# A change to a kernel

A Trainium2 kernel in raw Bass. Each change is traced through the code before it is run; then its result is given, and at the end why.

## The inputs

From the reference program:

~~~python
kernel_name = 'mk_gnn_resnorm_d2_gnn_r8_1fa59f'
~~~

The reference program's inputs, by name, type and shape:

~~~text
x: float32 [6250, 128]
src: int32 [100000]
dst: int32 [100000]
edge_attr_128: float32 [100000, 128]
edge_weight: float32 [100000]
L0_gnn_W1: float32 [128, 128]
L0_gnn_b1: float32 [128]
L0_gnn_W2: float32 [128, 128]
L0_gnn_b2: float32 [128]
L1_gnn_fc_w: float32 [128, 128]
L1_gnn_fc_r_w: float32 [128, 128]
L1_gnn_attn_w: float32 [1, 384]
L1_gnn_loop_w: float32 [128, 128]
~~~

## The kernel

This version passes the check below. Parts that the changes do not touch are left out, as marked.

~~~python
import concourse.bass as bass
from concourse import mybir
from contextlib import ExitStack
FP32 = mybir.dt.float32
BF16 = mybir.dt.bfloat16
I32 = mybir.dt.int32
ALU = mybir.AluOpType
ACT = mybir.ActivationFunctionType
AX = mybir.AxisListType
N, E, D = 6250, 100000, 128
P = 128
W = 128
GT = 8
T = -(-E // P)
G = -(-T // GT)
TC = G * GT
EB = -(-T // P)
FT = E // P
FR = E - FT * P
NB = -(-N // P)
NP = NB * P
NLAST = N - (NB - 1) * P
XW = D + 4
BW = 512
NK = -(-NP // BW)
MARGIN = (W - GT) // 2
R = 21
R0 = 20
NS = 4
NR = 4
ND = 16
NJ = 6
CH = [4] * 23 + [2, 2, 2]
HALO = 3 * P
DOFF = 2 * P
DLEN = DOFF + TC * P + 2 * P
FAR = float(1 << 20)
BIG = 1.0e30
EPS = 1.0e-5
SLOPE = 0.01
assert sum(CH) == G and TC - T < GT
def base(t):
    return min(max(GT * t - MARGIN, 0), NP - W)
def tiles(q):
    return range(q * GT, min((q + 1) * GT, T))
def pieces(t):
    b, out = base(t), []
    for k in range(b // BW, (b + W - 1) // BW + 1):
        lo, hi = max(b, k * BW), min(b + W, (k + 1) * BW)
        out.append((k, lo - k * BW, hi - k * BW, lo - b))
    return out
def blocks(k):
    return range(k * BW // P, min((k + 1) * BW // P, NB))
FIRST = [min(t for t in range(T) if any(p[0] == k for p in pieces(t))) for k in range(NK)]
LAST = [max(t for t in range(T) if any(p[0] == k for p in pieces(t))) for k in range(NK)]
CLOSE = [t // GT for t in LAST]
TURN = [q - 3 for q in CLOSE]
CHUNK = [sum(CH[:c]) for c in range(len(CH) + 1)]
STARTS = {CHUNK[c]: c for c in range(1, len(CH))}
NF = 8
assert all(CHUNK[c + NF] - CHUNK[c] >= R for c in range(len(CH) - NF))
def chunk_of(q):
    return next(c for c in range(len(CH)) if q < CHUNK[c + 1])
def turned_with(q):
    c = chunk_of(q)
    return c + 1 if q + 1 == CHUNK[c + 1] and c + 1 < len(CH) else c
def build(nc, x, src, dst, edge_attr, edge_weight, W1, b1, W2, b2, fc_w, fc_r_w, attn_w, loop_w, out):
    ctx = ExitStack()
    with ctx:
        def sb(name, shape, dt=FP32):
            return ctx.enter_context(nc.sbuf_tensor(name, shape, dt))
        def sem(name):
            return ctx.enter_context(nc.semaphore(name))
        def scratch(name, shape, dt=FP32):
            return nc.dram_tensor(name, shape, dt).ap()
        x1_d = scratch("x1_d", (NP, D))
        h1_d = scratch("h1_d", (NP, D))
        x2_d = scratch("x2_d", (NP, XW))
        lo_d = scratch("lo_d", (2 * P * P,), BF16)
        dpad_d = scratch("dpad_d", (DLEN,), I32)
        iota_i = sb("iota_i", [P, P], I32)
        pidx_i = sb("pidx_i", [P, 1], I32)
        iota = sb("iota", [P, P])
        iota_h = sb("iota_h", [P, P], BF16)
        pidx = sb("pidx", [P, 1])
        ident = sb("ident", [P, P])
        ones = sb("ones", [P, P])
        zero_h = sb("zero_h", [P, BW], BF16)
        epsc = sb("epsc", [P, 1])
        flag = sb("flag", [1, 1], I32)
        odd = sb("odd", [P, 4])
        ring = sb("ring", [P, R, GT, XW])
        rows = sb("rows", [P, NB, XW])
        SR = sb("SR", [P, NS + NR, GT, W])
        S, rh = SR[:, 0:NS], SR[:, NS:NS + NR]
        SH = SR[:, :, :, :].rearrange("p s t w -> p (s t w)").bitcast(BF16).rearrange("p (s t w) -> p s t w", s=ND, t=GT)
        srcC = sb("srcC", [P, TC], I32)
        rankC = sb("rankC", [P, TC])
        ewC = sb("ewC", [P, TC])
# ... lines 100 to 105 left out
        U = sb("U", [P, 4700])
# ... lines 107 to 140 left out
        b1B = sb("b1B", [P, D])
        b2B = sb("b2B", [P, D])
        bst = sb("bst", [P, 5, 6])
        mv = sb("mv", [P, 5, 2])
        sd = sb("sd", [P, 5])
        rs = sb("rs", [P, 5])
        setup = ring[:, R - 7:R].rearrange("p s t d -> p (s t d)")
        lanes = [setup[:, k * EB * P:(k + 1) * EB * P].rearrange("p (b t) -> p b t", t=P) for k in range(5)]
        srcR, dstR = lanes[0].bitcast(I32), lanes[1].bitcast(I32)
        ewR, srcF, dstF = lanes[2:5]
        baseT = setup[:, 5 * EB * P:5 * EB * P + TC]
        baseI = setup[:, 5 * EB * P + TC:5 * EB * P + 2 * TC].bitcast(I32)
        tmpC = setup[:, 5 * EB * P + 2 * TC:5 * EB * P + 3 * TC]
        loI = baseI[:, 0:2 * P].rearrange("p (b t) -> p b t", b=2)
        raw = ring[:, R - 8].rearrange("p t d -> p (t d)")
        fcw, fcrw, lw, a0B, a1B, a2B = (raw[:, k * D:(k + 1) * D] for k in range(6))
        aw3 = raw[0:3, 6 * D:7 * D]
        padI = ring[0:1, R - 9].rearrange("p t d -> p (t d)").bitcast(I32)
        flat = ring[:, :, :, :].rearrange("p s t d -> p (s t d)")
        wideA, wideB, wideC = (flat[:, k * NP:(k + 1) * NP] for k in range(3))
        wideD = rows[:, :, :].rearrange("p b d -> p (b d)")[:, 0:NP]
        wring = ring[:, 18]
        dstC, fC = cols[:, 0:TC], cols[:, TC:2 * TC]
        baseWi, baseW = U[:, 0:TC].bitcast(I32), U[:, TC:2 * TC]
        dcol, wcol, Wm = U[:, 1600:1600 + GT], U[:, 1608:1608 + GT], U[:, 1616:1617]
        stageW = U[:, 1624:1624 + GT].bitcast(I32)
        wred, wdiag, wden = U[:, 1664:1664 + P], U[:, 1792:1792 + 2 * P], U[:, 2048:2048 + NB]
        wtmp = U[:, 2112:2112 + 3 * NB].rearrange("p (k b) -> p k b", k=3)
        wx, wpre, wout, wxT = U[:, 2304:2304 + XW], Lb[:, 0, 0:D], Lb[:, 1, 0:D], Lb[:, 2, 0:D]
        ps = [ctx.enter_context(nc.psum_tensor(f"ps{k}", [P, BW], FP32)) for k in range(8)]
        sems = {}
        def s(name):
            if name not in sems:
                sems[name] = sem(name)
            return sems[name]
        gathered = [sem(f"gathered{j}") for j in range(R)]
        rh_loaded = [sem(f"rh_loaded{j}") for j in range(NR)]
        xres_loaded = [sem(f"xres_loaded{j}") for j in range(2)]
        lo_loaded = [sem(f"lo_loaded{j}") for j in range(2)]
        drows_loaded = [sem(f"drows_loaded{j}") for j in range(2)]
        first_landed = [sem(f"first_landed{j}") for j in range(NF)]
        block = ctx.enter_context(nc.Block())
        def landed(gg):
            return sum(16 * (len(tiles(g % G)) - (g >= 2 * G and g - 2 * G in STARTS)) for g in range(gg % R, gg + 1, R))
        def first_turns(c):
            return 16 * len(range(c, 0, -NF))
        def rh_turns(d):
            return 16 * (d // NR + 1) + 16 * sum(1 for e in range(d + 1) if e % G == G - 1 and e % NR == d % NR)
        def closed(p, k):
            return p * G + CLOSE[k] + 1
        def any_wide(eng):
            eng.wait_ge(s("flag_made"), 1)
            return eng.If(eng.value_load(flag[0:1, 0:1], min_val=0, max_val=1) != 0)
        def ecols(g):
            return bass.ds(g * GT, GT)
        @block.sync
        def _(sp):
            sp.wait_ge(s("pads_set"), 4)
            def load_rows(dram, tile, loaded, first):
                for b in range(first, EB - 1):
                    sp.dma_start(tile[:, b, :], dram[b * P * P:(b + 1) * P * P].rearrange("(t p) -> t p", p=P)).then_inc(loaded, 16)
                last = FT - (EB - 1) * P
                sp.dma_start(tile[0:last, EB - 1, :], dram[(EB - 1) * P * P:FT * P].rearrange("(t p) -> t p", p=P)).then_inc(loaded, 16)
                sp.dma_start(tile[last:last + 1, EB - 1, 0:FR], dram[FT * P:E].rearrange("(a n) -> a n", a=1)).then_inc(loaded, 16)
            sp.dma_start(srcR[:, 0, :], src[0:P * P].rearrange("(t p) -> t p", p=P)).then_inc(s("src0_loaded"), 16)
            load_rows(dst, dstR, s("dst_loaded"), 0)
            load_rows(edge_weight, ewR, s("ew_loaded"), 0)
            load_rows(src, srcR, s("src_loaded"), 1)
            for dram, tile in ((W1, w1), (W2, w2), (fc_w, fcw), (fc_r_w, fcrw), (loop_w, lw)):
                sp.dma_start(tile[:, :], dram[:, :]).then_inc(s("weights_loaded"), 16)
            sp.dma_start(aw3, attn_w.rearrange("a (k d) -> (a k) d", k=3)).then_inc(s("weights_loaded"), 16)
            for dram, tile in ((b1, b1B), (b2, b2B)):
                sp.dma_start(tile[:, :], dram.rearrange("(a d) -> a d", a=1).broadcast_to([P, D])).then_inc(s("weights_loaded"), 16)
            for b in range(0, NB - 1, 8):
                sp.dma_start(rows[:, b:b + 8, 0:D], x[b * P:(b + 8) * P, :].rearrange("(b p) d -> p b d", p=P)).then_inc(s("x_loaded"), 16)
            sp.dma_start(rows[0:NLAST, NB - 1, 0:D], x[(NB - 1) * P:N, :]).then_inc(s("x_loaded"), 16)
            sp.wait_ge(s("lo_made"), 1)
            sp.dma_start(lo_d.rearrange("(b t p) -> t b p", t=P, p=P), loH[:, :, :]).then_inc(s("lo_stored"), 16)
            sp.dma_start(dpad_d[DOFF:DOFF + E].rearrange("(p j) -> p j", p=125), dst.rearrange("(p j) -> p j", p=125)).then_inc(s("dpad_stored"), 16)
            sp.wait_ge(s("constants_set"), 1)
            sp.dma_start(dpad_d[0:DOFF].rearrange("(a n) -> a n", a=1), padI[:, 0:DOFF]).then_inc(s("dpad_stored"), 16)
            sp.dma_start(dpad_d[DOFF + E:DLEN].rearrange("(a n) -> a n", a=1), padI[:, DOFF:DOFF + DLEN - DOFF - E]).then_inc(s("dpad_stored"), 16)
            def load_rh(q, slot):
                n = min(GT, FT - q * GT)
                if n < GT:
                    sp.dma_start(rh[0:FR, slot, n, :], edge_attr[FT * P:E, :]).then_inc(rh_loaded[slot], 16)
                sp.dma_start(rh[:, slot, 0:n, :], edge_attr[q * GT * P:(q * GT + n) * P, :].rearrange("(t p) d -> p t d", p=P)
                             ).then_inc(rh_loaded[slot], 16)
            def load_lo(q):
                sp.dma_start(loB[:, q % 2, :], lo_d[q * GT * P:(q + 1) * GT * P].rearrange("(a n) -> a n", a=1).broadcast_to([P, GT * P])
                             ).then_inc(lo_loaded[q % 2], 16)
# ... lines 232 to 247 left out
            def load_xres(k):
                if k >= 2:
                    sp.wait_ge(s("residual_added"), k - 1)
                b0, b1_ = blocks(k)[0], blocks(k)[-1] + 1
                if b1_ * P <= N:
                    sp.dma_start(xres[:, k % 2, 0:b1_ - b0, :], x[b0 * P:b1_ * P, :].rearrange("(b p) d -> p b d", p=P)).then_inc(xres_loaded[k % 2], 16)
                else:
                    sp.dma_start(xres[0:NLAST, k % 2, 0, :], x[b0 * P:N, :]).then_inc(xres_loaded[k % 2], 16)
            load_xres(0)
# ... lines 257 to 263 left out
            def load_drows(c):
                t0, n = CHUNK[c] * GT, min(CHUNK[c + 1] * GT, T) - CHUNK[c] * GT
                first = DOFF + (t0 - 1) * P - 1
                sp.dma_start(dR[0:n, c % 2, :], bass.AP(dpad_d.tensor, first, [[P, n], [1, 386]])).then_inc(drows_loaded[c % 2], 16)
            sp.wait_ge(s("picked"), T)
            sp.wait_ge(s("rh_dotted"), G)
            load_drows(0)
            load_drows(1)
            for d in range(NR):
                load_rh(d, (G + d) % NR)
            for c in range(len(CH)):
                if c + 2 < len(CH):
                    sp.wait_ge(s("penned"), c + 1)
                    load_drows(c + 2)
                for q in range(CHUNK[c], CHUNK[c + 1]):
                    if q + NR < G:
                        sp.wait_ge(s("summed"), 2 * G + q + 1)
                        load_rh(q + NR, (G + q + NR) % NR)
            sp.wait_ge(s("out_stored"), 16 * NK)
            with any_wide(sp):
# ... lines 284 to 286 left out
                sp.wait_ge(s("wide_x1"), 1)
                sp.dma_start(x1_d.rearrange("(b p) d -> p b d", p=P), rows[:, :, 0:D]).then_inc(s("wide_x1_stored"), 16)
                sp.wait_ge(s("wide_h1"), NB)
                sp.dma_start(h1_d.rearrange("(b p) d -> p b d", p=P), rows[:, :, 0:D]).then_inc(s("wide_h1_stored"), 16)
                for b in range(NB):
                    if b:
                        sp.wait_ge(s("wide_res"), b)
                    sp.dma_start(wx[0:min(P, N - b * P), 0:D], x[b * P:min(N, (b + 1) * P), :]).then_inc(s("wide_xr"), 16)
                sp.wait_ge(s("wide_x2"), NB)
                sp.dma_start(x2_d.rearrange("(b p) d -> p b d", p=P), rows[:, :, :]).then_inc(s("wide_x2_stored"), 16)
                with sp.Fori(0, G - 1) as g:
                    sp.wait_ge(s("wide_group"), g + (4 * G + 1))
                    sp.sem_inc(s("sp_passed"))
                    sp.dma_start(rh[:, 0], edge_attr[bass.ds(g * (GT * P), GT * P), :].rearrange("(t p) d -> p t d", p=P)).then_inc(s("wide_rh"), 16)
                sp.wait_ge(s("wide_group"), 5 * G)
                n = FT - (G - 1) * GT
                sp.dma_start(rh[0:FR, 0, n, :], edge_attr[FT * P:E, :]).then_inc(s("wide_tail"), 16)
                sp.wait_ge(s("wide_tail"), 16)
                sp.dma_start(rh[:, 0, 0:n, :], edge_attr[(G - 1) * GT * P:FT * P, :].rearrange("(t p) d -> p t d", p=P)).then_inc(s("wide_rh"), 16)
                for b in range(NB):
                    if b:
                        sp.wait_ge(s("wide_pre"), b)
                    sp.dma_start(wx, x2_d[b * P:(b + 1) * P, :]).then_inc(s("wide_xr"), 16)
                    sp.wait_ge(s("wide_out"), b + 1)
                    sp.dma_start(out[b * P:min(N, (b + 1) * P), :], wout[0:min(P, N - b * P), :]).then_inc(s("wide_stored"), 16)
                sp.wait_ge(s("wide_stored"), 16 * NB)
        @block.gpsimd
        def _(pool):
            nc.gpsimd.memset(srcR[:, EB - 1, :], 0).then_inc(s("pads_set"), 1)
            nc.gpsimd.memset(dstR[:, EB - 1, :], int(FAR)).then_inc(s("pads_set"), 1)
            nc.gpsimd.memset(ewR[:, EB - 1, :], 0.0).then_inc(s("pads_set"), 1)
            nc.gpsimd.iota(iota_i[:, :], [[1, P]], base=0, channel_multiplier=0).then_inc(s("iota_made"), 1)
            nc.gpsimd.iota(pidx_i[:, :], [[1, 1]], base=0, channel_multiplier=1).then_inc(s("iota_made"), 1)
            nc.gpsimd.memset(rows[:, NB - 1, 0:D], 0.0).then_inc(s("pads_set"), 1)
            nc.gpsimd.iota(baseI, [[GT, TC]], base=-MARGIN, channel_multiplier=0).then_inc(s("iota_made"), 1)
            def gathers(p, table, width):
                for q in range(G):
                    gg = p * G + q
                    if p == 0 and q == R0:
                        pool.wait_ge(s("x1_stored"), 16 * 7)
                    if p == 0 and q == R - 9:
                        pool.wait_ge(s("setup_done"), 1)
                        pool.wait_ge(s("dpad_stored"), 48)
                    if gg >= R:
                        pool.wait_ge(s("summed"), gg - R + 1)
                    for k, t in enumerate(tiles(q)):
                        landing = first_landed[STARTS[q] % NF] if p == 2 and k == 0 and q in STARTS else gathered[gg % R]
                        pool.indirect_dma_start(ring[:, gg % R, k, 0:width], None, (x if p == 0 and q < R0 else table)[:, :],
                                                bass.IndirectOffsetOnAxis(ap=srcC[:, t:t + 1], axis=0)).then_inc(landing, 16)
                    if p == 0 and q == P // GT - 1:
                        pool.wait_ge(s("cols_copied"), 7)
            pool.wait_ge(s("cols_copied"), 1)
            gathers(0, x1_d, D)
            pool.wait_ge(s("h1_stored"), 16 * NK)
            gathers(1, h1_d, D)
            pool.wait_ge(s("x2_stored"), 16 * NK)
            gathers(2, x2_d, XW)
            def wide_gathers(n, phase, table, width, stored):
                pool.wait_ge(stored, 16)
                with pool.Fori(0, G) as g:
                    pool.wait_ge(s("wide_group"), g + (phase * G + 1))
                    pool.sem_inc(s("pool_passed"))
                    nc.gpsimd.tensor_copy(stageW, srcC[:, ecols(g)]).then_inc(s("wide_staged"), 1)
                    pool.wait_ge(s("wide_staged"), g + (n * G + 1))
                    pool.sem_inc(s("pool_passed"))
                    for k in range(GT):
                        pool.indirect_dma_start(wring[:, k, 0:width], None, table[:, :],
                                                bass.IndirectOffsetOnAxis(ap=stageW[:, k:k + 1], axis=0)).then_inc(s("wide_gathered"), 16)
            with any_wide(pool):
                pool.wait_ge(s("out_stored"), 16 * NK)
                nc.gpsimd.iota(baseWi, [[GT, TC]], base=-MARGIN, channel_multiplier=0).then_inc(s("wide_iota"), 1)
                wide_gathers(0, 1, x1_d, D, s("wide_x1_stored"))
                wide_gathers(1, 2, h1_d, D, s("wide_h1_stored"))
                wide_gathers(2, 3, x2_d, XW, s("wide_x2_stored"))
                wide_gathers(3, 4, x2_d, D, s("wide_x2_stored"))
        @block.tensor
        def _(pe):
            pe.wait_ge(s("ident_made"), 1)
            turns = [0]
            def rows_to_cols(tile, first, n):
                i = turns[0]
                turns[0] += 1
                if i >= 4:
                    pe.wait_ge(s("cols_copied"), i - 3)
                for b in range(n):
                    last = nc.tensor.transpose(ps[i % 4][:, b * P:(b + 1) * P], tile[:, first + b, :], ident[:, :])
                last.then_inc(s("cols_ready"), 1)
# ... lines 374 to 394 left out
            def clear(bank, m):
                nc.tensor.matmul(bank, zero_h[0:1, 0:m], zero_h[0:1, :], start=True, stop=False)
            def deg_cols(k):
                pe.wait_ge(s("deg_evac"), k + 1)
                for j, b in enumerate(blocks(k)):
                    last = nc.tensor.matmul(ps[5][:, b:b + 1], deg3[:, k % 2, j * P:(j + 1) * P], ones[0:3, 0:1], start=True, stop=True)
                last.then_inc(s("deg_cols"), 1)
            for q in range(G):
                pe.wait_ge(s("deg_onehot"), q + 1)
                for j, t in enumerate(tiles(q)):
                    for k, lo, hi, w0 in pieces(t):
                        if t == FIRST[k]:
                            if k >= 2:
                                pe.wait_ge(s("deg_evac"), k - 1)
                            clear(ps[6 + k % 2][0:3, :], 3)
                        last = nc.tensor.matmul(ps[6 + k % 2][0:3, lo:hi], ewP[:, t, :], SH[:, q % ND, j, w0:w0 + hi - lo],
                                                start=False, stop=t == LAST[k])
                last.then_inc(s("deg_summed"), 1)
                for k in range(NK):
                    if CLOSE[k] == q - 1:
                        deg_cols(k)
            deg_cols(NK - 1)
            def lookup(q):
                pe.wait_ge(s("lo_onehot"), q + 1)
                if q >= 2:
                    pe.wait_ge(s("prod_made"), q - 1)
                for j in range(GT):
                    for part in range(3):
                        last = nc.tensor.matmul(ps[3 + q % 2][:, 64 * j:64 * j + NB], ohL[:, q % 2, j * P:(j + 1) * P], tab[:, part, :],
                                                start=part == 0, stop=part == 2)
                last.then_inc(s("looked_up"), 1)
            def open_bank(p, k):
                if p * NK + k >= 2:
                    pe.wait_ge(s("evacd"), p * NK + k - 1)
                acc = ps[(p * NK + k) % 2]
                clear(acc[:, :], P)
                if p == 2:
                    clear(ps[2 + k % 2][:, :], P)
                    return
                if p == 1:
                    pe.wait_ge(s("h1_made"), k + 1)
                for j, b in enumerate(blocks(k)):
                    nc.tensor.matmul(acc[:, j * P:(j + 1) * P], rows[:, b, 0:D], ident[:, :], start=False, stop=False)
            def sum_group(p, q):
                gg = p * G + q
                pe.wait_ge(gathered[gg % R], landed(gg))
                if p == 2:
                    if q in STARTS:
                        pe.wait_ge(first_landed[STARTS[q] % NF], first_turns(STARTS[q]))
                    pe.wait_ge(rh_loaded[(G + q) % NR], rh_turns(G + q))
                pe.wait_ge(s("S_built"), gg + 1)
                for j, t in enumerate(tiles(q)):
                    for k, lo, hi, w0 in pieces(t):
                        if t == FIRST[k]:
                            open_bank(p, k)
                        last = nc.tensor.matmul(ps[(p * NK + k) % 2][:, lo:hi], ring[:, gg % R, j, 0:D], S[:, gg % NS, j, w0:w0 + hi - lo],
                                                start=False, stop=t == LAST[k])
                        if p == 2:
                            last = nc.tensor.matmul(ps[2 + k % 2][:, lo:hi], rh[:, (G + q) % NR, j, :], S[:, gg % NS, j, w0:w0 + hi - lo],
                                                    start=False, stop=t == LAST[k])
                last.then_inc(s("summed"), 1)
            def layer(p, k, weight):
                gb = p * NK + k
                pe.wait_ge(s("evacd"), gb + 1)
                if gb:
                    pe.wait_ge(s("l_free"), gb)
                for j, b in enumerate(blocks(k)):
                    last = nc.tensor.matmul(ps[2][:, j * P:(j + 1) * P], aggT[:, gb % 2, j * P:(j + 1) * P], weight[:, :], start=True, stop=True)
                last.then_inc(s("l_prod"), 1)
            def s1_rows(k):
                pe.wait_ge(s("diag_made"), k + 1)
                if k:
                    pe.wait_ge(s("s1B_made"), k)
                for j, b in enumerate(blocks(k)):
                    last = nc.tensor.matmul(ps[3][:, j * P:(j + 1) * P], ones[:, :], diag[:, j, :], start=True, stop=True)
                last.then_inc(s("s1_spread"), 1)
            pe.wait_ge(s("tab_split"), 1)
            pe.wait_ge(s("x1_made"), 7)
            pe.wait_ge(s("x1_made_act"), 7)
            lookup(0)
            for q in range(G):
                if q + 1 < R0:
                    lookup(q + 1)
                sum_group(0, q)
# ... lines 479 to 496 left out
            def turn_e(c):
                t0, n = CHUNK[c] * GT, min(CHUNK[c + 1] * GT, T) - CHUNK[c] * GT
                pe.wait_ge(s("e_made"), c + 1)
                if c:
                    pe.wait_ge(s("shifted"), c)
                for h in range(3):
                    last = nc.tensor.transpose(ps[4][0:n, h * P:(h + 1) * P], eC[:, t0 + h:t0 + h + n], ident[:, :])
                last.then_inc(s("e_turned"), 1)
            def turn_alpha(c):
                t0, n = CHUNK[c] * GT, min(CHUNK[c + 1] * GT, T) - CHUNK[c] * GT
                pe.wait_ge(s("alpha_rows"), c + 1)
                nc.tensor.transpose(ps[5][:, 0:n], alR[0:n, :], ident[0:n, 0:n]).then_inc(s("alpha_turned"), 1)
            def turn_x(k):
                if k:
                    pe.wait_ge(s("xT_evac"), k)
                for j, b in enumerate(blocks(k)):
                    last = nc.tensor.transpose(ps[7][:, j * P:(j + 1) * P], rows[:, b, 0:D], ident[:, :])
                last.then_inc(s("xT_made"), 1)
            def fin(k):
                return ps[6][:, 0:len(blocks(k)) * P] if k + 1 < NK else ps[7][:, 2 * P:3 * P]
            def begin_out(k):
                pe.wait_ge(s("xT_evac"), k + 1)
                if 0 < k < NK - 1:
                    pe.wait_ge(s("fin_free"), k)
                xT = x2T if k + 1 < NK else tail[:, 0]
                nc.tensor.matmul(fin(k), zero_h[0:1, 0:P], zero_h[0:1, 0:len(blocks(k)) * P], start=True, stop=False)
                for j, b in enumerate(blocks(k)):
                    blk = slice(j * P, (j + 1) * P)
                    nc.tensor.matmul(fin(k)[:, blk], xT[:, blk], wz[:, :], start=False, stop=False)
            def end_out(k):
                pe.wait_ge(s("evacd"), 2 * NK + k + 1)
                ax, ar = (aggx, aggr) if k + 1 < NK else (tail[:, 1], tail[:, 2])
                for j, b in enumerate(blocks(k)):
                    blk = slice(j * P, (j + 1) * P)
                    nc.tensor.matmul(fin(k)[:, blk], ax[:, blk], fcwT[:, :], start=False, stop=False)
                    last = nc.tensor.matmul(fin(k)[:, blk], ar[:, blk], fcrwT[:, :], start=False, stop=j + 1 == len(blocks(k)))
                last.then_inc(s("fin_prod"), 1)
            pe.wait_ge(s("s1B_made"), NK)
            turn_e(0)
            turn_alpha(0)
            for c in range(len(CH)):
                for q in range(CHUNK[c], CHUNK[c + 1]):
                    if q + 1 == CHUNK[c + 1] and c + 1 < len(CH):
                        turn_e(c + 1)
                    sum_group(2, q)
                    for k in range(NK):
# ... lines 543 to 546 left out
                        if TURN[k] == q:
                            turn_x(k)
                if c + 1 < len(CH):
                    turn_alpha(c + 1)
            end_out(NK - 1)
            def wide_sums(ph, gathers_in, emit):
                with pe.Fori(0, G) as g:
                    if ph:
                        pe.wait_ge(s("wide_gathered"), g * (16 * GT) + 16 * GT * (gathers_in * G + 1))
                    if ph == 3:
                        pe.wait_ge(s("wide_rh"), g * 16 + 16)
                    pe.sem_inc(s("pe_passed"))
                    with pe.Fori(0, NB) as r:
                        pe.wait_ge(s("wide_S"), g * NB + r + (ph * G * NB + 1))
                        emit()
            def wide_node_sum(at):
                for k in range(GT):
                    last = nc.tensor.matmul(ps[2][:, at:at + 1], S[:, 0, k, :], ones[:, 0:1], start=k == 0, stop=k == GT - 1)
                return last
            def wide_row_sum(a, tile):
                for k in range(GT):
                    last = nc.tensor.matmul(ps[2][:, a * W:(a + 1) * W], tile[:, k, 0:D], S[:, 0, k, :], start=k == 0, stop=k == GT - 1)
                return last
            def wide_agg():
                wide_row_sum(0, wring)
                wide_row_sum(1, rh[:, 0])
                wide_node_sum(2 * W).then_inc(s("wide_summed"), 1)
            def wide_layer(l, weight):
                for b in range(NB):
                    blk = slice(b * P, (b + 1) * P)
                    pe.wait_ge(s("wide_u"), l * NB + b + 1)
                    nc.tensor.transpose(ps[0][:, 0:P], rows[:, b, 0:D], ident[:, :]).then_inc(s("wide_turned"), 1)
                    pe.wait_ge(s("wide_self"), l * NB + b + 1)
                    nc.tensor.matmul(ps[1][:, 0:D], wideA[:, blk], weight[:, :], start=True, stop=True).then_inc(s("wide_prod"), 1)
# ... lines 581 to 603 left out
        def _(act):
# ... lines 605 to 617 left out
            def evacuate(p, k):
# ... lines 619 to 621 left out
                if p == 2:
                    if 0 < k < NK - 1:
                        act.wait_ge(s("fin_prod"), k)
                    ax, ar = (aggx, aggr) if k + 1 < NK else (tail[:, 1], tail[:, 2])
                    nc.scalar.copy(ax[:, 0:n], ps[gb % 2][:, 0:n])
                    nc.scalar.copy(ar[:, 0:n], ps[2 + k % 2][:, 0:n]).then_inc(s("evacd"), 1)
                    return
                if gb >= 2:
                    act.wait_ge(s("l_prod"), gb - 1)
# ... lines 631 to 641 left out
            def spread_s1(k):
                n = len(blocks(k))
                act.wait_ge(s("s1_spread"), k + 1)
                if k >= 2:
                    act.wait_ge(s("picked"), sum(1 for t in range(T) if (base(t) + W - 1) // BW < k - 1))
                if k:
                    act.wait_ge(s("s1B_made"), k)
                    nc.scalar.copy(s1B[:, k % 2, 0:P], s1B[:, 1 - k % 2, BW:BW + P])
                nc.scalar.copy(s1B[:, k % 2, P:P + n * P], ps[3][:, 0:n * P]).then_inc(s("s1B_made"), 1)
# ... lines 651 to 660 left out
            def copy_x(k):
                n = len(blocks(k))
                act.wait_ge(s("xT_made"), k + 1)
                if 0 < k < NK - 1:
                    act.wait_ge(s("fin_prod"), k)
                if k + 1 < NK:
                    nc.scalar.copy(x2T[:, 0:n * P], ps[7][:, 0:n * P]).then_inc(s("xT_evac"), 1)
                else:
                    nc.scalar.copy(tail[:, 0], ps[7][:, 0:P]).then_inc(s("xT_evac"), 1)
            def at(k):
                return slice(0, len(blocks(k))) if k + 1 < NK else slice(4, 5)
            def root(k):
                act.wait_ge(s("stats_made"), NK + k + 1)
                nc.scalar.activation(sd[:, at(k)], mv[:, at(k), 1], ACT.Sqrt, bias=epsc[:, 0:1]).then_inc(s("std_made"), 1)
            def store(k):
                n = len(blocks(k))
                act.wait_ge(s("out_made"), k + 1)
                b0, b1_ = blocks(k)[0], blocks(k)[-1] + 1
                if b1_ * P <= N:
                    o = outT[:, 0:n * P].rearrange("p (b d) -> p b d", d=D)
                    act.dma_start(out[b0 * P:b1_ * P, :].rearrange("(b p) d -> p b d", p=P), o).then_inc(s("out_stored"), 16)
                else:
                    act.dma_start(out[b0 * P:N, :], tail[0:NLAST, 3]).then_inc(s("out_stored"), 16)
            def exponent(c):
                n = min(CHUNK[c + 1] * GT, T) - CHUNK[c] * GT
                act.wait_ge(s("shifted"), c + 1)
                nc.scalar.activation(ex[0:n, :], ex[0:n, :], ACT.Exp).then_inc(s("e_exp"), 1)
            for c in range(len(CH)):
                exponent(c)
                for k in range(NK - 2):
                    if chunk_of(CLOSE[k] + 6) == c:
                        root(k)
                        store(k)
                if c + 1 == len(CH):
                    nc.scalar.activation(sd[:, 4:5], epsc[:, 0:1], ACT.Sqrt)
                for q in range(G):
                    for k in range(NK):
                        if turned_with(q) == c and TURN[k] == q:
                            copy_x(k)
                        if turned_with(q) == c and CLOSE[k] == q:
                            evacuate(2, k)
            root(NK - 2)
# ... lines 703 to 725 left out
        def _(dve):
            v = nc.vector
            steps = [0]
            def link(ins):
                steps[0] += 1
                ins.then_inc(s("dve_step"), 1)
                dve.wait_ge(s("dve_step"), steps[0])
# ... lines 733 to 742 left out
            def cols_from(first, n):
                ncol[0] += 1
                dve.wait_ge(s("cols_ready"), ncol[0])
                return slice(first * P, min((first + n) * P, TC)), ps[(ncol[0] - 1) % 4][:, 0:min(n * P, TC - first * P)]
            at, got = cols_from(0, 1)
            v.tensor_copy(srcC[:, at], got).then_inc(s("cols_copied"), 1)
            dve.wait_ge(s("dst_loaded"), 16 * (EB + 1))
            v.tensor_copy(dstF, dstR).then_inc(s("dstF_made"), 1)
# ... lines 751 to 764 left out
            for first, n in ((1, 4), (5, EB - 5)):
                at, got = cols_from(first, n)
                v.tensor_copy(srcC[:, at], got).then_inc(s("cols_copied"), 1)
            v.memset(zero_h[:, :], 0.0)
            v.memset(ones[:, :], 1.0)
# ... lines 770 to 776 left out
            dve.wait_ge(s("cols_copied"), 7)
            link(v.tensor_scalar(hiI, srcC[:, 0:R0 * GT], 7, None, ALU.arith_shift_right))
            link(v.tensor_copy(hiC, hiI))
            def weights():
# ... lines 781 to 792 left out
            def find_odd():
                link(v.tensor_tensor(tmpC, rankC[:, :], baseT, ALU.add))
                link(v.tensor_tensor(dstF.rearrange("p b t -> p (b t)")[:, 0:T - 1], tmpC[:, 0:T - 1], tmpC[:, 1:T], ALU.is_equal))
                link(v.tensor_reduce(odd[:, 0:1], dstF.rearrange("p b t -> p (b t)")[:, 0:T - 1], AX.X, ALU.max))
                link(v.tensor_scalar(tmpC, rankC[:, :], 0.0, None, ALU.is_lt))
                link(v.tensor_reduce(odd[:, 1:2], tmpC[:, 0:T], AX.X, ALU.max))
                link(v.tensor_scalar(tmpC, rankC[:, :], float(W), None, ALU.is_ge))
                link(v.scalar_tensor_tensor(tmpC, rankC[:, :], FAR / 2, tmpC, ALU.is_lt, ALU.mult))
                link(v.tensor_reduce(odd[:, 2:3], tmpC[:, 0:T], AX.X, ALU.max))
                v.tensor_reduce(odd[:, 3:4], odd[:, 0:3], AX.X, ALU.max).then_inc(s("odd_found"), 1)
                dve.wait_ge(s("odd_found"), 1)
                dve.sem_inc(s("setup_done"), 1)
            def set_flag():
                dve.wait_ge(s("odd_turned"), 1)
                link(v.tensor_reduce(odd[0:1, 0:1], ps[4][0:1, 0:P], AX.X, ALU.max))
                v.tensor_copy(flag[:, :], odd[0:1, 0:1]).then_inc(s("flag_made"), 1)
            for q in range(G):
                if q >= ND:
                    dve.wait_ge(s("deg_summed"), q - ND + 1)
                for j, t in enumerate(tiles(q)):
                    last = v.tensor_scalar(SH[:, q % ND, j, :], iota_h[:, :], rankC[:, t:t + 1], None, ALU.is_equal)
                last.then_inc(s("deg_onehot"), 1)
# ... lines 815 to 836 left out
            def build_S(p, q, w):
                gg = p * G + q
                if gg >= NS:
                    dve.wait_ge(s("summed"), gg - NS + 1)
                for j, t in enumerate(tiles(q)):
                    last = v.tensor_scalar(S[:, gg % NS, j, :], iota[:, :], rankC[:, t:t + 1], w[:, t:t + 1], ALU.is_equal, ALU.mult)
                last.then_inc(s("S_built"), 1)
            def lo_onehot(q):
                dve.wait_ge(lo_loaded[q % 2], 16 * (q // 2 + 1))
                if q >= 2:
                    dve.wait_ge(s("looked_up"), q - 1)
                v.tensor_scalar(ohL[:, q % 2, :], loB[:, q % 2, :], pidx[:, 0:1], None, ALU.is_equal).then_inc(s("lo_onehot"), 1)
            def select(q):
                at = slice(q * GT, (q + 1) * GT)
                link(v.tensor_tensor(maskH, iota[:, 0:NB].unsqueeze(1).broadcast_to([P, GT, NB]),
                                     hiC[:, at].unsqueeze(2).broadcast_to([P, GT, NB]), ALU.is_equal))
                dve.wait_ge(s("looked_up"), q + 1)
                v.tensor_tensor(prod, ps[3 + q % 2][:, :].rearrange("p (t a) -> p t a", t=GT)[:, :, 0:NB], maskH, ALU.mult
                                ).then_inc(s("prod_made"), 1)
                dve.wait_ge(s("prod_made"), q + 1)
                link(v.tensor_reduce(wraw[:, at], prod, AX.X, ALU.add))
                v.tensor_tensor(wraw[:, at], wraw[:, at], ewC[:, at], ALU.mult).then_inc(s("selected"), 1)
                dve.wait_ge(s("selected"), q + 1)
            def rh_dot(d):
                dve.wait_ge(rh_loaded[d % NR], rh_turns(d))
                for j, t in enumerate(tiles(d)):
                    last = v.scalar_tensor_tensor(rh[:, d % NR, j, :], rh[:, d % NR, j, :], 1.0, v2B[:, :], ALU.mult, ALU.mult,
                                                  accum_out=s2C[:, t:t + 1])
                last.then_inc(s("rh_dotted"), 1)
            def hidden(k):
                dve.wait_ge(s("l_prod"), k + 1)
                if k >= 2:
                    dve.wait_ge(s("h1_made"), k - 1)
                for j, b in enumerate(blocks(k)):
                    last = v.scalar_tensor_tensor(u[:, k % 2, j * P:(j + 1) * P], ps[2][:, j * P:(j + 1) * P], dinv[:, b:b + 1], b1B[:, :],
                                                  ALU.mult, ALU.add)
                last.then_inc(s("l_free"), 1)
            lo_onehot(0)
            done = 0
            for q in range(G):
                if q < R0:
                    if q + 1 < R0:
                        lo_onehot(q + 1)
                    select(q)
                build_S(0, q, wraw if q < R0 else ewC)
                if q == R0 + 5:
                    set_flag()
# ... lines 884 to 927 left out
                last.then_inc(s("diag_made"), 1)
            def pick(t):
                k = (base(t) + W - 1) // BW
                at = P + base(t) - k * BW
                dve.wait_ge(s("s1B_made"), k + 1)
                if t >= NJ:
                    dve.wait_ge(s("picked"), t - NJ + 1)
                v.scalar_tensor_tensor(junk[:, t % NJ, :], iota[:, :], rankC[:, t:t + 1], s1B[:, k % 2, at:at + W], ALU.is_equal, ALU.mult,
                                       accum_out=s1C[:, t:t + 1]).then_inc(s("picked"), 1)
            dve.wait_ge(s("h1_stored"), 16 * NK)
            done = 0
            for q in range(G):
                build_S(1, q, ewC)
                for k in range(NK):
                    if CLOSE[k] == q - 2:
                        hidden2(k)
                    if CLOSE[k] == q - 3:
                        normal(k)
                end = sum(1 for t in range(T) for k in ((base(t) + W - 1) // BW,) if k + 1 < NK and CLOSE[k + 1] <= q - 5)
                for t in range(done, min(end, done + 10)):
                    pick(t)
                done = max(done, min(end, done + 10))
            for k in range(NK):
                if CLOSE[k] > G - 3:
                    hidden2(k)
                if CLOSE[k] > G - 4:
                    normal(k)
            for t in range(done, T):
                pick(t)
            dve.wait_ge(s("picked"), T)
            v.memset(eC[:, 0:1], 0.0)
            v.memset(eC[:, T + 1:TC + 2], 0.0)
            link(v.tensor_tensor(s1C[:, 0:T], s1C[:, 0:T], s2C[:, 0:T], ALU.add))
            lanes2 = ring[:, :, :, :].rearrange("p s t d -> p (s t) d")
            def scores(c):
                for q in range(CHUNK[c], CHUNK[c + 1]):
                    dve.wait_ge(gathered[(2 * G + q) % R], landed(2 * G + q))
                if c + 1 < len(CH):
                    dve.wait_ge(first_landed[(c + 1) % NF], first_turns(c + 1))
                a, b = CHUNK[c] * GT + (c > 0), min(CHUNK[c + 1] * GT + 1, T)
                at = a
                while at < b:
                    place = (2 * G + at // GT) % R * GT + at % GT
                    n = min(b - at, R * GT - place)
                    last = v.tensor_tensor(eC[:, 1 + at:1 + at + n], lanes2[:, place:place + n, D], s1C[:, at:at + n], ALU.add)
                    at += n
                link(last)
                v.scalar_tensor_tensor(eC[:, 1 + a:1 + b], eC[:, 1 + a:1 + b], SLOPE, eC[:, 1 + a:1 + b], ALU.mult, ALU.max
                                       ).then_inc(s("e_made"), 1)
            def segments(c):
                n = min(CHUNK[c + 1] * GT, T) - CHUNK[c] * GT
                dve.wait_ge(drows_loaded[c % 2], 16 * (c // 2 + 1))
                v.tensor_tensor(same[0:n, :], dR[0:n, c % 2, 1:386], dR[0:n, c % 2, 0:385], ALU.is_equal).then_inc(s("penned"), 1)
                dve.wait_ge(s("penned"), c + 1)
                link(v.tensor_scalar(pen[0:n, :], same[0:n, :], -1.0, BIG, ALU.add, ALU.mult))
            def maxima(c):
                n = min(CHUNK[c + 1] * GT, T) - CHUNK[c] * GT
                e = ps[4][0:n, 0:HALO]
                dve.wait_ge(s("e_turned"), c + 1)
                link(v.tensor_tensor_scan(mx[0:n, :], pen[0:n, 0:HALO], e, -BIG, ALU.add, ALU.max))
                link(v.tensor_tensor_scan(mxr[0:n, ::-1], pen[0:n, 1:HALO + 1][:, ::-1], mx[0:n, ::-1], -BIG, ALU.add, ALU.max))
                v.tensor_tensor(ex[0:n, :], e, mxr[0:n, :], ALU.subtract).then_inc(s("shifted"), 1)
            def alphas(c):
                n = min(CHUNK[c + 1] * GT, T) - CHUNK[c] * GT
                dve.wait_ge(s("e_exp"), c + 1)
                link(v.tensor_tensor_scan(den[0:n, :], same[0:n, 0:HALO], ex[0:n, :], 0.0, ALU.mult, ALU.add))
                link(v.tensor_tensor_scan(denr[0:n, ::-1], pen[0:n, 1:HALO + 1][:, ::-1], den[0:n, ::-1], -BIG, ALU.add, ALU.max))
                link(v.reciprocal(denr[0:n, P:2 * P], denr[0:n, P:2 * P]))
                v.tensor_tensor(alR[0:n, :], ex[0:n, P:2 * P], denr[0:n, P:2 * P], ALU.mult).then_inc(s("alpha_rows"), 1)
            def alpha_cols(c):
                t0, n = CHUNK[c] * GT, min(CHUNK[c + 1] * GT, T) - CHUNK[c] * GT
                dve.wait_ge(s("alpha_turned"), c + 1)
                link(v.tensor_copy(alC[:, t0:t0 + n], ps[5][:, 0:n]))
            def at(k):
                return slice(0, len(blocks(k))) if k + 1 < NK else slice(4, 5)
            def summed_up(k):
                n = len(blocks(k))
                return (pre2[:, 0:n * P] if k + 1 < NK else tail[:, 4]).rearrange("p (b d) -> p b d", d=D)
            def statistics(k):
                n = len(blocks(k))
                b0 = blocks(k)[0]
                dve.wait_ge(s("fin_prod"), k + 1)
                got = ps[6][:, 0:n * P] if k + 1 < NK else ps[7][:, 2 * P:3 * P]
                o = summed_up(k)
                v.scalar_tensor_tensor(o, got.rearrange("p (b d) -> p b d", d=D), 0.0, rows[:, b0:b0 + n, 0:D], ALU.max, ALU.add
# ... lines 1013 to 1020 left out
            def normalise(k):
                n = len(blocks(k))
                o = summed_up(k)
                dve.wait_ge(s("std_made"), NK + k + 1)
                link(v.reciprocal(rs[:, at(k)], sd[:, at(k)]))
                made = outT if k + 1 < NK else tail[:, 3]
                if 0 < k < NK - 1:
                    dve.wait_ge(s("out_stored"), 16 * k)
                for j in range(n):
                    i = at(k).start + j
                    last = v.tensor_scalar(made[:, j * P:(j + 1) * P], o[:, j, :], mv[:, i, 0:1], rs[:, i:i + 1], ALU.subtract, ALU.mult)
                last.then_inc(s("out_made"), 1)
            for c in range(len(CH)):
                scores(c)
                segments(c)
                maxima(c)
                alphas(c)
                alpha_cols(c)
                for q in range(CHUNK[c], CHUNK[c + 1]):
                    build_S(2, q, alC)
                    for k in range(NK - 2):
# ... lines 1042 to 1049 left out
            def across(col):
                return col.unsqueeze(2).broadcast_to([P, GT, W])
            def wide_group(g, phase):
                dve.wait_ge(s("wide_added"), g * NB + (phase * G * NB + 1))
                dve.sem_inc(s("dve_passed"))
                v.tensor_copy(dcol, dstC[:, ecols(g)]).then_inc(s("wide_group"), 1)
                dve.wait_ge(s("wide_group"), g + (phase * G + 1))
                dve.sem_inc(s("dve_passed"))
# ... lines 1058 to 1073 left out
            def wide_add(target, got):
                return v.tensor_tensor(target, target, got, ALU.add)
            def wide_layer(l, bias):
                for b in range(NB):
# ... lines 1078 to 1080 left out
                    dve.wait_ge(s("wide_prod"), l * NB + b + 1)
                    if l == 0 and b:
                        dve.wait_ge(s("wide_h1"), b)
                    v.scalar_tensor_tensor(wpre, ps[1][:, 0:D], dinv[:, b:b + 1], bias, ALU.mult, ALU.add).then_inc(s("wide_u"), 1)
# ... lines 1085 to 1089 left out
            def wide_stats(n):
                link(v.bn_stats(bst[:, 0, :], wpre))
                v.bn_aggr(mv[:, 0, :], bst[:, 0, :]).then_inc(s("wide_stats"), 1)
                dve.wait_ge(s("wide_std"), n + 2)
                link(v.reciprocal(rs[:, 0:1], sd[:, 0:1]))
            def wide_normal(b, res, ready, dest):
                dve.wait_ge(ready, b + 1)
                dve.wait_ge(s("wide_xr"), 16 * (b + 1))
                v.tensor_tensor(wpre, wpre, res, ALU.add).then_inc(s("wide_res"), 1)
                dve.wait_ge(s("wide_res"), b + 1)
                wide_stats(b)
                link(v.tensor_scalar(dest, wpre, mv[:, 0, 0:1], rs[:, 0:1], ALU.subtract, ALU.mult))
            with any_wide(dve):
# ... lines 1103 to 1108 left out
                dve.sem_inc(s("wide_added"), 1)
                wide_sums(0, 0, lambda r: wide_add(dinv[:, bass.ds(r, 1)], ps[2][:, 0:1]))
                dve.wait_ge(s("wide_added"), G * NB + 1)
                link(v.tensor_scalar(dinv[:, :], dinv[:, :], 1.0, None, ALU.add))
# ... lines 1113 to 1121 left out
                link(v.memset(wideA, 0.0))
                wide_sums(1, 1, lambda r: wide_add(wideA[:, bass.ds(r * P, P)], ps[2][:, 0:W]))
                dve.wait_ge(s("wide_x1_stored"), 16)
                dve.sem_inc(s("wide_u"), 1)
                wide_layer(0, b1B[:, :])
                dve.wait_ge(s("wide_h1_stored"), 16)
                link(v.memset(wideA, 0.0))
                wide_sums(2, 2, lambda r: wide_add(wideA[:, bass.ds(r * P, P)], ps[2][:, 0:W]))
                wide_layer(1, b2B[:, :])
                link(v.memset(wideA, -BIG))
                z = S[:, 1]
                with dve.Fori(0, G) as g:
# ... lines 1134 to 1140 left out
                    with dve.Fori(0, NB) as r:
# ... lines 1142 to 1149 left out
                        dve.sem_inc(s("dve_passed"))
                        v.tensor_tensor(wideA[:, bass.ds(r * P, P)], wideA[:, bass.ds(r * P, P)], wred, ALU.max)
                        v.tensor_scalar(dcol, dcol, float(P), None, ALU.subtract).then_inc(s("wide_added"), 1)
                        dve.wait_ge(s("wide_added"), g * NB + r + (3 * G * NB + 2))
# ... lines 1154 to 1171 left out
                with dve.Fori(0, G) as g:
# ... lines 1173 to 1176 left out
                    with dve.Fori(0, NB) as r:
                        s1row, mrow = (a[:, bass.ds(r * P, P)].unsqueeze(1).broadcast_to([P, GT, W]) for a in (wideC, wideD))
                        step = g * (5 * NB) + r * 5
                        v.tensor_tensor(z, s1row, across(wcol), ALU.add).then_inc(s("wide_soft"), 1)
# ... lines 1181 to 1195 left out
                        dve.sem_inc(s("dve_passed"))
                        wide_add(wideA[:, bass.ds(r * P, P)], ps[2][:, 0:W])
                        wide_add(wideB[:, bass.ds(r * P, P)], ps[2][:, W:2 * W])
                        wide_add(wden[:, bass.ds(r, 1)], ps[2][:, 2 * W:2 * W + 1]).then_inc(s("wide_soft"), 1)
                        dve.wait_ge(s("wide_soft"), step + 5)
                        dve.sem_inc(s("dve_passed"))
# ... lines 1202 to 1220 left out
_INS = ['x', 'src', 'dst', 'edge_attr_128', 'edge_weight', 'L0_gnn_W1', 'L0_gnn_b1', 'L0_gnn_W2', 'L0_gnn_b2', 'L1_gnn_fc_w', 'L1_gnn_fc_r_w', 'L1_gnn_attn_w', 'L1_gnn_loop_w']
_OUTS = [((6250, 128), 'float32')]
def kernel(**inputs):
# ... lines 1224 to 1229 left out
    for name in _INS:
        a = _np.ascontiguousarray(inputs[name])
        arrays[f"in_{name}_dram"] = a
        args.append(nc.dram_tensor(f"in_{name}_dram", a.shape, _mybir.dt.from_np(a.dtype), kind="ExternalInput").ap())
    for i, (shape, dtype) in enumerate(_OUTS):
        dt = _mybir.dt.from_np(_np.dtype(dtype))
        args.append(nc.dram_tensor(f"out_{i}_dram", shape, dt, kind="ExternalOutput").ap())
    build(nc, *args)
    r = _run(nc, [arrays], core_ids=[0])
    got = tuple(r.results[0][f"out_{i}_dram"] for i in range(len(_OUTS)))
    return got[0]
~~~

## The check

Each version is built for the chip and then run in the instruction-level simulator with its race detector on. The run must end, and the outputs must be finite and agree with the reference within bounds. A version can fail by a data race, a semaphore race, a deadlock, NaN or inf, wrong values, a read of memory that it has not written, or a refusal by the build. The simulator fills memory that was never written with NaN and refuses most reads of bytes that still belong to an earlier tile.

## Change 1, to the kernel above

~~~diff
--- before.py
+++ after.py
@@ -56,9 +56,7 @@
 CLOSE = [t // GT for t in LAST]
 TURN = [q - 3 for q in CLOSE]
 CHUNK = [sum(CH[:c]) for c in range(len(CH) + 1)]
-STARTS = {CHUNK[c]: c for c in range(1, len(CH))}
-NF = 8
-assert all(CHUNK[c + NF] - CHUNK[c] >= R for c in range(len(CH) - NF))
+LANES = 3
 def chunk_of(q):
     return next(c for c in range(len(CH)) if q < CHUNK[c + 1])
 def turned_with(q):
@@ -173,17 +171,15 @@
             if name not in sems:
                 sems[name] = sem(name)
             return sems[name]
-        gathered = [sem(f"gathered{j}") for j in range(R)]
+        landed = [sem(f"landed{j}") for j in range(LANES)]
         rh_loaded = [sem(f"rh_loaded{j}") for j in range(NR)]
         xres_loaded = [sem(f"xres_loaded{j}") for j in range(2)]
         lo_loaded = [sem(f"lo_loaded{j}") for j in range(2)]
         drows_loaded = [sem(f"drows_loaded{j}") for j in range(2)]
-        first_landed = [sem(f"first_landed{j}") for j in range(NF)]
         block = ctx.enter_context(nc.Block())
-        def landed(gg):
-            return sum(16 * (len(tiles(g % G)) - (g >= 2 * G and g - 2 * G in STARTS)) for g in range(gg % R, gg + 1, R))
-        def first_turns(c):
-            return 16 * len(range(c, 0, -NF))
+        def await_rows(eng, p, ts):
+            for i in [p * T + t for t in ts][-LANES:]:
+                eng.wait_ge(landed[i % LANES], 16 * (i // LANES + 1))
         def rh_turns(d):
             return 16 * (d // NR + 1) + 16 * sum(1 for e in range(d + 1) if e % G == G - 1 and e % NR == d % NR)
         def closed(p, k):
@@ -330,9 +326,11 @@
                     if gg >= R:
                         pool.wait_ge(s("summed"), gg - R + 1)
                     for k, t in enumerate(tiles(q)):
-                        landing = first_landed[STARTS[q] % NF] if p == 2 and k == 0 and q in STARTS else gathered[gg % R]
+                        i = p * T + t
+                        if i >= LANES:
+                            pool.wait_ge(landed[i % LANES], 16 * (i // LANES))
                         pool.indirect_dma_start(ring[:, gg % R, k, 0:width], None, (x if p == 0 and q < R0 else table)[:, :],
-                                                bass.IndirectOffsetOnAxis(ap=srcC[:, t:t + 1], axis=0)).then_inc(landing, 16)
+                                                bass.IndirectOffsetOnAxis(ap=srcC[:, t:t + 1], axis=0)).then_inc(landed[i % LANES], 16)
                     if p == 0 and q == P // GT - 1:
                         pool.wait_ge(s("cols_copied"), 7)
             pool.wait_ge(s("cols_copied"), 1)
@@ -437,10 +435,8 @@
                     nc.tensor.matmul(acc[:, j * P:(j + 1) * P], rows[:, b, 0:D], ident[:, :], start=False, stop=False)
             def sum_group(p, q):
                 gg = p * G + q
-                pe.wait_ge(gathered[gg % R], landed(gg))
+                await_rows(pe, p, tiles(q))
                 if p == 2:
-                    if q in STARTS:
-                        pe.wait_ge(first_landed[STARTS[q] % NF], first_turns(STARTS[q]))
                     pe.wait_ge(rh_loaded[(G + q) % NR], rh_turns(G + q))
                 pe.wait_ge(s("S_built"), gg + 1)
                 for j, t in enumerate(tiles(q)):
@@ -960,11 +956,8 @@
             link(v.tensor_tensor(s1C[:, 0:T], s1C[:, 0:T], s2C[:, 0:T], ALU.add))
             lanes2 = ring[:, :, :, :].rearrange("p s t d -> p (s t) d")
             def scores(c):
-                for q in range(CHUNK[c], CHUNK[c + 1]):
-                    dve.wait_ge(gathered[(2 * G + q) % R], landed(2 * G + q))
-                if c + 1 < len(CH):
-                    dve.wait_ge(first_landed[(c + 1) % NF], first_turns(c + 1))
                 a, b = CHUNK[c] * GT + (c > 0), min(CHUNK[c + 1] * GT + 1, T)
+                await_rows(dve, 2, range(a, b))
                 at = a
                 while at < b:
                     place = (2 * G + at // GT) % R * GT + at % GT
~~~

### Trace

**Step 1, the diff by hunk.**
- Constants: `STARTS`, `NF` and its assert go; `LANES = 3` comes.
- Semaphores: `gathered[0..20]` and `first_landed[0..7]` go; `landed[0..2]` comes. The function `landed(gg)` and `first_turns` go; `await_rows` comes.
- `gathers`: each gather gets `i = p*T + t`, a wait on `landed[i % 3]` from i = 3 on, and increments that lane.
- `sum_group`: one wait on the slot semaphore, plus the start-of-chunk wait, becomes `await_rows(pe, p, tiles(q))`.
- `scores`: the group waits and the next-chunk wait become `await_rows(dve, 2, range(a, b))`.

No buffer, bank, shape or address changes.

**Step 2, the numbering.** T = ceil(100000/128) = 782, G = 98, and `tiles(97)` is 776..781, six tiles. `gathers` issues q from 0 upward and t in order, so i runs 0..781, 782..1563, 1564..2345 with no gaps. The k-th gather on lane L is therefore i = 3k + L, and after it completes the lane holds 16(k+1). The padding tiles 782 and 783 are never issued and never counted, because both sides use `tiles(q)` and T.

**Step 3, the producer's wait.** `pool.wait_ge(landed[i % LANES], 16 * (i // LANES))`.
- i = 0, 1, 2: no wait.
- i = 3: lane 0 ≥ 16, which is gather 0 complete.
- i = 782 (p = 1, t = 0): lane 2, 16·260 = 4160. Earlier gathers on lane 2 are 2, 5, ..., 779, which number 260. The count agrees across the pass boundary.
- i = 2345: lane 2, 16·781 = 12496; the final value is 12512.

The Trainium skill's DMA page warns that two DMAs in flight on one semaphore can fill each other's count, and that only the full 16 means all data has landed. Could two gathers share a lane in flight? No: gather i is issued only after the lane shows the full 16·(i//3), and all earlier gathers of the lane sum to exactly that. Partial increments of i cannot exist before then.

**Step 4, the consumer on TensorE.** `[p * T + t for t in ts][-LANES:]`.
- p = 0, q = 0: i = 5, 6, 7. Waits: lane 2 ≥ 32, lane 0 ≥ 48, lane 1 ≥ 48. Lane 0 covers 0, 3, 6; lane 1 covers 1, 4, 7; lane 2 covers 2, 5. All eight tiles are covered.
- p = 1, q = 50: tiles 400..407, i = 1187, 1188, 1189; lanes 2, 0, 1; values 16·396, 16·397, 16·397. All earlier i on each lane are included.
- p = 2, q = 97: i = 2343, 2344, 2345, all lanes ≥ 12512. This equals the final total, so it can be reached.

Three consecutive integers always hit three different lanes, and every `tiles(q)` has at least six entries.

Question: can gather i+3 raise the lane while TensorE still waits for i, making a wait that different increments can meet? Gather i+3 is issued only when the lane already holds the awaited value, so the threshold is crossed only by gather i's last increment. Further increments leave a `ge` wait true. No reset touches these lanes in the printed lines. The wait has one meaning on every schedule.

**Step 5, the consumer on VectorE.** `a, b = CHUNK[c] * GT + (c > 0), min(CHUNK[c + 1] * GT + 1, T)`.
- c = 0: a = 0, b = 33; waits for tiles 30, 31, 32, i = 1594, 1595, 1596. The read covers tiles 0..32, including the first tile of group 4.
- c = 12: CHUNK = 48, a = 385, b = 417; the last wait is for tile 416.
- c = 25: CHUNK = 96, a = 769, b = 782; waits for 779, 780, 781. Tile 768 was read in c = 24.

The old code kept the chunk's first gather on its own semaphore because its group mates were in flight on the slot semaphore. Is that case now open? Tile 32 is i = 1596 on lane 0; its next lane mate is tile 35, issued only after tile 32 has landed. Tiles 33 and 34 use the other lanes, and their waits for tiles 30 and 31 also end before them. The removed special case is closed by the pool's wait.

**Step 6, ring reuse.** `if gg >= R: pool.wait_ge(s("summed"), gg - R + 1)` stays, ahead of the lane wait. TensorE's reads finish before `summed`. VectorE's read of column D in `scores(c)` precedes `build_S(2, q, alC)` for that group, with `link(last)` waiting for completion; `sum_group` waits for `S_built`. A chunk's first tile, read one chunk early, is overwritten only after its own group is summed. At q = 12 and 20 of pass 0 the waits for `setup_done`, `dpad_stored` and `x1_stored` are unchanged. `wide_gathers` writes slot 18 only after `out_stored`.

**Step 7, deadlock.** The new pool wait depends only on an already issued DMA, which waits for no engine. `scores(c)` needs tile 8·CHUNK[c+1], in group CHUNK[c+1]. At c = 20 that is q = 84, gg = 280, whose slot needs `summed` ≥ 260, i.e. group 63 of pass 2, before CHUNK[20] = 80. For c = 0, gg = 200 needs `summed` ≥ 180, a pass 1 group. The last gather of pass 1 needs nothing from pass 2. No cycle forms; fewer gathers in flight only costs time.

**Step 8, build matters.** Semaphores drop from 29 to 3 here. Wait values reach 12512; the wide path's `wide_gathered` thresholds reach 16·8·98·4 = 50176, so the range is not new. `landed` is now a list: every printed call of the old function is replaced, and no printed line names `STARTS`, `gathered` or `first_landed` any more. The omitted lines cannot be judged for such names. `i` in `gathers` collides with nothing printed there. The added waits take no memory operand.

**Step 9, weighing.** No suspicion leads to a failure. The riskiest access is VectorE's early read of a next chunk's first tile, `lanes2[:, place:place + n, D]`, while its group mates are still landing. `pool.wait_ge(landed[i % LANES], 16 * (i // LANES))` closes it by keeping each lane to one gather in flight. Small residual doubt lies in the omitted lines and in how the detector treats increments beyond an already met threshold. The forecast is a pass.

Verdict before the run: it passes the check (chance of passing: 92 in 100).

### Result

The version passed the check. It also gave the right result on a Trainium2 chip.

## Why change 1 passed

A near version failed with a semaphore race:

~~~text
SemaphoreRace: Pool (I-1011) waits for semaphore $100 gathered0 >= 16, which can be met by Pool (I-1002) (incremented it to 16) and also by Pool (I-1008) (incremented it to 48): on hardware the wait may pass after either.
~~~

From that version to this one (the hunks that bear on the fault; one other is left out):

~~~diff
--- before.py
+++ after.py
@@ -57,8 +57,5 @@
 TURN = [q - 3 for q in CLOSE]
 CHUNK = [sum(CH[:c]) for c in range(len(CH) + 1)]
-STARTS = {CHUNK[c]: c for c in range(1, len(CH))}
-NF = 8
-PACE = 3
-assert all(CHUNK[c + NF] - CHUNK[c] >= R for c in range(len(CH) - NF))
+LANES = 3
 def chunk_of(q):
     return next(c for c in range(len(CH)) if q < CHUNK[c + 1])
@@ -175,15 +172,13 @@
                 sems[name] = sem(name)
             return sems[name]
-        gathered = [sem(f"gathered{j}") for j in range(R)]
+        landed = [sem(f"landed{j}") for j in range(LANES)]
         rh_loaded = [sem(f"rh_loaded{j}") for j in range(NR)]
         xres_loaded = [sem(f"xres_loaded{j}") for j in range(2)]
         lo_loaded = [sem(f"lo_loaded{j}") for j in range(2)]
         drows_loaded = [sem(f"drows_loaded{j}") for j in range(2)]
-        first_landed = [sem(f"first_landed{j}") for j in range(NF)]
         block = ctx.enter_context(nc.Block())
-        def landed(gg):
-            return sum(16 * (len(tiles(g % G)) - (g >= 2 * G and g - 2 * G in STARTS)) for g in range(gg % R, gg + 1, R))
-        def first_turns(c):
-            return 16 * len(range(c, 0, -NF))
+        def await_rows(eng, p, ts):
+            for i in [p * T + t for t in ts][-LANES:]:
+                eng.wait_ge(landed[i % LANES], 16 * (i // LANES + 1))
         def rh_turns(d):
             return 16 * (d // NR + 1) + 16 * sum(1 for e in range(d + 1) if e % G == G - 1 and e % NR == d % NR)
@@ -333,12 +327,9 @@
                         pool.wait_ge(s("summed"), gg - R + 1)
                     for k, t in enumerate(tiles(q)):
-                        landing = first_landed[STARTS[q] % NF] if p == 2 and k == 0 and q in STARTS else gathered[gg % R]
-                        earlier = [g for g in sent[-PACE:-PACE + 1] if g[0] // G == p]
-                        for g, j in earlier:
-                            if not (p == 2 and j == 0 and g - 2 * G in STARTS):
-                                pool.wait_ge(gathered[g % R], landed(g) - 16 * (len(tiles(g % G)) - 1 - j))
-                        sent.append((gg, k))
+                        i = p * T + t
+                        if i >= LANES:
+                            pool.wait_ge(landed[i % LANES], 16 * (i // LANES))
                         pool.indirect_dma_start(ring[:, gg % R, k, 0:width], None, (x if p == 0 and q < R0 else table)[:, :],
-                                                bass.IndirectOffsetOnAxis(ap=srcC[:, t:t + 1], axis=0)).then_inc(landing, 16)
+                                                bass.IndirectOffsetOnAxis(ap=srcC[:, t:t + 1], axis=0)).then_inc(landed[i % LANES], 16)
                     if p == 0 and q == P // GT - 1:
                         pool.wait_ge(s("cols_copied"), 7)
@@ -445,8 +436,6 @@
             def sum_group(p, q):
                 gg = p * G + q
-                pe.wait_ge(gathered[gg % R], landed(gg))
+                await_rows(pe, p, tiles(q))
                 if p == 2:
-                    if q in STARTS:
-                        pe.wait_ge(first_landed[STARTS[q] % NF], first_turns(STARTS[q]))
                     pe.wait_ge(rh_loaded[(G + q) % NR], rh_turns(G + q))
                 pe.wait_ge(s("S_built"), gg + 1)
@@ -968,9 +957,6 @@
             lanes2 = ring[:, :, :, :].rearrange("p s t d -> p (s t) d")
             def scores(c):
-                for q in range(CHUNK[c], CHUNK[c + 1]):
-                    dve.wait_ge(gathered[(2 * G + q) % R], landed(2 * G + q))
-                if c + 1 < len(CH):
-                    dve.wait_ge(first_landed[(c + 1) % NF], first_turns(c + 1))
                 a, b = CHUNK[c] * GT + (c > 0), min(CHUNK[c + 1] * GT + 1, T)
+                await_rows(dve, 2, range(a, b))
                 at = a
                 while at < b:
~~~

The easiest place to break is a lane shared by many gathers in flight. The Trainium skill's DMA page states the rule: a DMA raises its semaphore in pieces up to 16, so with two in flight on one semaphore a count may mix both.

`pool.wait_ge(landed[i % LANES], 16 * (i // LANES))` stands before each gather from i = 3 on. The value equals the sum of all earlier gathers on that lane, so each lane has at most one gather in flight. A count of `16 * (i // LANES + 1)` then has one meaning: gather i has landed. In `await_rows` the last three indices always fall on three different lanes, which covers every earlier gather too.

The near version kept the slot's semaphore and waited for a partial sum, `landed(g) - 16 * (len(tiles(g % G)) - 1 - j)`. The fourth gather's pacing wait is likely I-1011: `gathered0 >= 16` while three gathers could be raising `gathered0`. The message says both I-1002, taking it to 16, and I-1008, taking it to 48, can meet it.

TensorE there waited for the full `landed(gg)`, so an early pass would likely have loosened only the pacing. That effect on a chip is not run. The passing version gave the right result on a chip.

The trace in hindsight. The forecast was right. Step 3 decided it: the producer's wait equals everything issued earlier on the lane, so one gather per lane is in flight. Step 4 closed the TensorE side and step 5 the early read of a next chunk's first tile, with tile 35 as the next lane mate of tile 32.

The remark in step 8 that `wide_gathered` thresholds reach 50176 rests on left-out calls of `wide_sums`; the printed `wide_gathers` calls give 50176 as the total of the increments. The absence of old names in omitted lines was also unseen. The result settles that doubt as far as the build goes, and the doubt about how the detector treats increments beyond a threshold already met.

To carry over. When DMA completion waits are regrouped onto shared semaphores, check that every increment a wait does not count is ordered after that wait or after the increments it counts (here, before each DMA the issuer waits for the full sum of all earlier ones on that semaphore), and that consumers are ordered after the completion of every DMA they read from (here, they wait on every lane their tiles use).
